# A change to a kernel

A Trainium2 kernel in raw Bass for eight cores. Each change is traced through the code before it is run; then its result is given, and at the end why.

## The inputs

From the reference program:

~~~python
kernel_name = 'mk_seq_postln_d1_jaxref_1024_c28d5e'
def setup_inputs(seed: int = 0):
    np.random.seed(seed)
    _w = jnp.asarray
    def _L0_attn_setup():
        import jax, jax.numpy as jnp
        import numpy as np
        DIM = 1024
        B, S = (4, 4096)
        key = jax.random.key(seed)
        ks = jax.random.split(key, 8)
        scale = 1.0 / np.sqrt(DIM)
        x = jax.random.normal(ks[0], (B, S, DIM), dtype=jnp.float32)
        Wk = jax.random.normal(ks[1], (DIM, DIM), dtype=jnp.float32) * scale
        Wv = jax.random.normal(ks[2], (DIM, DIM), dtype=jnp.float32) * scale
        Wr = jax.random.normal(ks[3], (DIM, DIM), dtype=jnp.float32) * scale
        Wo = jax.random.normal(ks[4], (DIM, DIM), dtype=jnp.float32) * scale
        time_decay = jax.random.normal(ks[5], (DIM,), dtype=jnp.float32) * 0.01 - 5.0
        time_first = jax.random.normal(ks[6], (DIM,), dtype=jnp.float32) * 0.01
        return {'x': x, 'Wk': Wk, 'Wv': Wv, 'Wr': Wr, 'Wo': Wo, 'time_decay': time_decay, 'time_first': time_first}
    _L0_attn_in = _L0_attn_setup()
    def _L0_ffn_setup():
        import jax, jax.numpy as jnp
        import numpy as np
        IN_F = 1024
        OUT_F = 1024
        N_EXPERTS = 8
        TOP_K = 2
        key = jax.random.key(seed)
        ks = jax.random.split(key, 5)
        scale_in = 1.0 / np.sqrt(IN_F)
        x = jax.random.normal(ks[0], (4, 2048, IN_F), dtype=jnp.float32)
        W_experts = jax.random.uniform(ks[1], (N_EXPERTS, OUT_F, IN_F), jnp.float32, -scale_in, scale_in)
        b_experts = jax.random.uniform(ks[2], (N_EXPERTS, OUT_F), jnp.float32, -scale_in, scale_in)
        W_router = jax.random.uniform(ks[3], (N_EXPERTS, IN_F), jnp.float32, -scale_in, scale_in)
        b_router = jax.random.uniform(ks[4], (N_EXPERTS,), jnp.float32, -scale_in, scale_in)
        return {'x': x, 'W_experts': W_experts, 'b_experts': b_experts, 'W_router': W_router, 'b_router': b_router}
    _L0_ffn_in = _L0_ffn_setup()
    _d = {
        "L0_attn_x": _L0_attn_in["x"],
        "L0_attn_Wk": _L0_attn_in["Wk"],
        "L0_attn_Wv": _L0_attn_in["Wv"],
        "L0_attn_Wr": _L0_attn_in["Wr"],
        "L0_attn_Wo": _L0_attn_in["Wo"],
        "L0_attn_time_decay": _L0_attn_in["time_decay"],
        "L0_attn_time_first": _L0_attn_in["time_first"],
        "L0_ffn_W_experts": _L0_ffn_in["W_experts"],
        "L0_ffn_b_experts": _L0_ffn_in["b_experts"],
        "L0_ffn_W_router": _L0_ffn_in["W_router"],
        "L0_ffn_b_router": _L0_ffn_in["b_router"],
    }
    _x0 = _d["L0_attn_x"]
    _d["L0_attn_x"] = jax.random.normal(jax.random.fold_in(jax.random.key(seed), 1), (8, 2048, 1024), dtype=_x0.dtype)
    del _x0
    return _d
~~~

## The kernel

This version passes the check below. Parts that the changes do not touch are left out, as marked.

~~~python
import numpy as np
import concourse.bass as bass
import concourse.mybir as mybir
from concourse.bass_utils import run_bass_kernel_spmd
from contextlib import ExitStack
F32 = mybir.dt.float32
BF16 = mybir.dt.bfloat16
I32 = mybir.dt.int32
AF = mybir.ActivationFunctionType
ALU = mybir.AluOpType
AX = mybir.AxisListType
T = 2048
D = 1024
DC = 8
NE = 8
NCH = 4
TT = 16
GT = (8, 4, 4)
G0 = (0, 8, 12)
EARLY = 9
NT = 39
REACH = (23, 31, NT)
TD = 11
TL = 4
EPS = 1e-5
W0 = 16512
SEQ = [(c, ec) for c in (0, 1) for ec in range(DC)] + [(2, ec) for ec in range(5)]
for _ec in range(3):
    SEQ += [(3, _ec), (2, _ec + 5)]
SEQ += [(3, ec) for ec in range(3, DC)]
POS = {unit: u for u, unit in enumerate(SEQ)}
def build_nc():
    nc = bass.Bass("TRN2", target_bir_lowering=False)
    xh = nc.dram_tensor("xh", [NCH, 4, 128, 1024], F32, kind="ExternalInput").ap()
    xt = nc.dram_tensor("xt", [T, D], F32, kind="ExternalInput").ap()
    wp = nc.dram_tensor("wp", [DC, 3, 128, 1024], F32, kind="ExternalInput").ap()
    wo = nc.dram_tensor("wo", [D, D], F32, kind="ExternalInput").ap()
    we = nc.dram_tensor("we", [NE, D, D], F32, kind="ExternalInput").ap()
    wrt = nc.dram_tensor("wrt", [128, DC * NE], F32, kind="ExternalInput").ap()
    brt = nc.dram_tensor("brt", [128, NE], F32, kind="ExternalInput").ap()
    bex = nc.dram_tensor("bex", [NE, D], F32, kind="ExternalInput").ap()
    td = nc.dram_tensor("td", [128, DC], F32, kind="ExternalInput").ap()
    tf = nc.dram_tensor("tf", [128, DC], F32, kind="ExternalInput").ap()
    out = nc.dram_tensor("out", [T, D], F32, kind="ExternalOutput").ap()
    xs_d = nc.dram_tensor("xs_d", [NT * 128, D], BF16).ap()
    ys_d = nc.dram_tensor("ys_d", [NT * 128, D], BF16).ap()
    with ExitStack() as outer:
        def osb(name, shape, dt=F32, st=outer):
            return st.enter_context(nc.sbuf_tensor(name, shape, dt))
        def sem(name):
            return outer.enter_context(nc.semaphore(name))
# ... lines 52 to 54 left out
        W = [osb(f"W{dc}", [128, NE * 1024], BF16) for dc in range(DC)]
        X1 = osb("X1", [128, TT * 1024], BF16)
        ident = osb("ident", [128, 128], BF16)
# ... lines 58 to 110 left out
        xr = [osb(f"xr{i}", [128, 1024], F32, ph1) for i in range(3)]
        x1T = osb("x1T", [128, 1024], BF16, ph1)
        wob = osb("wob", [128, DC * 1024], BF16, ph1)
        ph1.close()
        xsT = [osb(f"xsT{i}", [128, 1024], BF16) for i in range(4)]
        yb = [osb(f"yb{i}", [128, 1024], BF16) for i in range(2)]
        g1b = [osb(f"g1b{i}", [128, 1024], BF16) for i in range(3)]
        g2b = [osb(f"g2b{i}", [128, 1024], BF16) for i in range(3)]
        bexb = osb("bexb", [NE, D], BF16)
        gT = osb("gT", [NE, 1024], BF16)
        with ExitStack() as ph2:
            cmpB = osb("cmpB", [128, 30 * 32], BF16, ph2)
        z = [osb(f"z{i}", [128, 1024]) for i in range(3)]
        psR = outer.enter_context(nc.psum_tensor("psR", [128, 512], F32))
        psY = outer.enter_context(nc.psum_tensor("psY", [128, 1024], F32))
        with ExitStack() as q1:
            psT = q1.enter_context(nc.psum_tensor("psT", [128, 1024], BF16))
        psB = outer.enter_context(nc.psum_tensor("psB", [128, 512], F32))
        with ExitStack() as q2:
            psP = [q2.enter_context(nc.psum_tensor(f"psP{i}", [128, 512], F32)) for i in range(4)]
        pr = [outer.enter_context(nc.psum_tensor(f"pr{i}", [128, 1024], F32)) for i in range(2)]
        ring = [psY] + pr
        d_small = sem("d_small")
        d_wrt, d_bex, d_wo = sem("d_wrt"), sem("d_bex"), sem("d_wo")
# ... lines 135 to 138 left out
        d_xr = [sem(f"d_xr{i}") for i in range(3)]
        d_zero = sem("d_zero")
        d_sc = [sem(f"d_sc{g}") for g in range(3)]
        d_xs = [sem(f"d_xs{i}") for i in range(4)]
        d_ys = [sem(f"d_ys{i}") for i in range(2)]
        d_g1 = [sem(f"d_g1_{i}") for i in range(3)]
        d_g2 = [sem(f"d_g2_{i}") for i in range(3)]
        d_gt = [sem(f"d_gt{i}") for i in range(TL)]
        d_out = [sem(f"d_out{i}") for i in range(3)]
        d_outt = sem("d_outt")
        zero_done = sem("zero_done")
        iota_done, consts_done = sem("iota_done"), sem("consts_done")
        lam_done, decay_done = sem("lam_done"), sem("decay_done")
        pe_v, pe_k, pe_r = sem("pe_v"), sem("pe_k"), sem("pe_r")
        v_ev, kv_done, th_ev, attn_done = sem("v_ev"), sem("kv_done"), sem("th_ev"), sem("attn_done")
        dve_step, act_step = sem("dve_step"), sem("act_step")
        pe_y, y_done, ln_done, x1_done = sem("pe_y"), sem("y_done"), sem("ln_done"), sem("x1_done")
        pe_tp, x1T_ev, pe_rt = sem("pe_tp"), sem("x1T_ev"), sem("pe_rt")
        sel_done, pe_rank, slot_done, te_done = sem("sel_done"), sem("pe_rank"), sem("slot_done"), sem("te_done")
        dl_done, ex_done, gate_done = sem("dl_done"), sem("ex_done"), sem("gate_done")
        pe_fm, yb_ev = sem("pe_fm"), sem("yb_ev")
        pe_gt, gT_ev, pe_bia, bia_done = sem("pe_gt"), sem("gT_ev"), sem("pe_bia"), sem("bia_done")
        dg_done, pe_sum = sem("dg_done"), sem("pe_sum")
        z1_done, z_done, ln2_done, o_done = sem("z1_done"), sem("z_done"), sem("ln2_done"), sem("o_done")
        def xcol(c, dc):
            o = 7 * 1024 + dc % 2 * 512
            return W[c % 2 * 4 + dc // 2][:, o:o + 512]
        def fbuf(j):
            return pr[j % 2] if j < 8 else ring[(j - 8) % 3]
        def wcol(ec, kind, dc):
            n = ec * 3 + kind
            o = (4 + n // 8) * 1024 + dc * 128
            return W[n % 8][:, o:o + 128]
        def dcol_of(i, k):
            o = ((i - TD) * 2 + k) * 128
            return X1[:, o:o + 128]
        block = outer.enter_context(nc.Block())
        @block.gpsimd
        def _(g):
            def xpiece(c, i, s):
                g.dma_start(out=W[c % 2 * 4 + i][:, 7 * 1024:8 * 1024], in_=xh[c, i, :, :]).then_inc(s, 16)
            def wblock(ec, kind):
                n = ec * 3 + kind
                o = (4 + n // 8) * 1024
                g.dma_start(out=W[n % 8][:, o:o + 1024], in_=wp[ec, kind, :, :]).then_inc(d_w[n], 16)
            def expert(e, dcs=range(DC)):
                for dc in dcs:
                    g.dma_start(out=W[dc][:, e * 1024:(e + 1) * 1024],
                                in_=we[e, dc * 128:(dc + 1) * 128, :]).then_inc(d_we[e], 16)
# ... lines 188 to 206 left out
            g.dma_start(out=wrt_sb[:], in_=wrt[:, :]).then_inc(d_wrt, 16)
            g.wait_ge(pe_r, 8)
            for i in range(4):
                xpiece(2, i, d_x[2])
            expert(0)
            expert(1)
            g.wait_ge(pe_r, 16)
            for i in range(4):
                xpiece(3, i, d_x[3])
            expert(2)
            expert(3)
            def scatter(tiles, s):
                for t in tiles:
                    for k in range(2):
                        g.indirect_dma_start(
                            out=xs_d,
                            out_offset=bass.IndirectOffsetOnAxis(ap=slot[:, k * TT + t:k * TT + t + 1], axis=0),
                            in_=X1[:, t * 1024:(t + 1) * 1024], in_offset=None).then_inc(s, 16)
            def over_block(n):
                g.wait_ge((pe_v, pe_k, pe_r)[n % 3], POS[3, n // 3] + 1)
                expert(4 + n // 8, (n % 8,))
            for n in range(9):
                over_block(n)
            g.wait_ge(pe_r, POS[2, 7] + 1)
            expert(7, range(4))
            for n in range(9, 15):
                over_block(n)
            g.wait_ge(d_zero, 16)
            g.wait_ge(slot_done, 1)
            g.wait_ge(x1_done, GT[0])
            scatter(range(0, 2), d_sc[0])
            for n in range(15, 18):
# ... lines 239 to 243 left out
            for n in range(21, 24):
                over_block(n)
            g.wait_ge(pe_r, 32)
            expert(7, range(4, 8))
            scatter(range(6, 8), d_sc[0])
            for grp in (1, 2):
                g.wait_ge(slot_done, grp + 1)
                g.wait_ge(x1_done, G0[grp] + GT[grp])
                scatter(range(G0[grp], G0[grp] + GT[grp]), d_sc[grp])
            g.dma_start(out=bexb[:], in_=bex[:, :]).then_inc(d_bex, 16)
            def gather(t, k, dst, s):
                rows = REACH[(t >= 8) + (t >= 12)] * 128
                g.indirect_dma_start(
                    out=dst[:], out_offset=None, in_=ys_d[0:rows, :],
                    in_offset=bass.IndirectOffsetOnAxis(ap=slot[:, k * TT + t:k * TT + t + 1], axis=0)
                ).then_inc(s, 16)
            def stored(grp):
                for i in range(2):
                    g.wait_ge(d_ys[i], 16 * len(range(i, REACH[grp], 2)))
            stored(0)
            for t in range(TD):
                if t == G0[1]:
                    stored(1)
                    gather(TD, 0, g1b[2], d_g1[2])
                    gather(TD, 1, g2b[2], d_g2[2])
                if t >= 2:
                    g.wait_ge(z_done, t - 1)
                gather(t, 0, g1b[t % 2], d_g1[t % 2])
# ... lines 272 to 277 left out
        def _(t):
            te_reg = t.alloc_register("te_reg")
            def unit(u):
                c, ec = SEQ[u]
                for kind in range(3):
                    done = (pe_v, pe_k, pe_r)[kind]
                    n = 3 * u + kind
                    if c == 0:
                        t.wait_ge(d_w[ec * 3 + kind], 16)
                    if c and ec == 0 and kind == 0:
                        t.wait_ge(d_x[c], 64)
                    if n >= 4:
                        t.wait_ge((v_ev, kv_done, th_ev)[(n - 4) % 3], (n - 4) // 3 + 1)
                    for dc in range(DC):
                        if n == 0 and dc % 2 == 0:
                            t.wait_ge(d_x0[dc // 2], 16)
                        ins = t.matmul(psP[n % 4][:, :], wcol(ec, kind, dc), xcol(c, dc),
                                       start=(dc == 0), stop=(dc == DC - 1))
                    ins.then_inc(done, 1)
# ... lines 297 to 317 left out
            def otr(i):
                t.wait_ge(x1_done, i + 1)
                if i == 0:
                    t.wait_ge(consts_done, 1)
                else:
                    t.wait_ge(x1T_ev, i)
                for dc in range(DC):
                    ins = t.transpose(psT[:, dc * 128:(dc + 1) * 128],
                                      X1[:, i * 1024 + dc * 128:i * 1024 + (dc + 1) * 128], ident[:])
                ins.then_inc(pe_tp, 1)
            def ort(i):
                t.wait_ge(x1T_ev, i + 1)
                if i == 0:
                    t.wait_ge(d_wrt, 16)
                if i == 8:
                    t.wait_ge(slot_done, 1)
                if i == 12:
                    t.wait_ge(sel_done, 2)
                for dc in range(DC):
                    ins = t.matmul(psR[:, i * 8:(i + 1) * 8], x1T[:, dc * 128:(dc + 1) * 128],
                                   wrt_sb[:, dc * 8:(dc + 1) * 8], start=(dc == 0), stop=(dc == DC - 1))
                ins.then_inc(pe_rt, 1)
            def rank(grp):
                nt = GT[grp]
                n, o = nt * 8, 128
                t.wait_ge(sel_done, grp + 1)
                if grp:
                    t.wait_ge(slot_done, grp)
                ps = psY if grp else psR
                if grp == 1:
                    t.wait_ge(y_done, TT)
                t.matmul(ps[:, o:o + n], low_q[:], selb[:, 0:n], start=True, stop=False)
                t.matmul(ps[:, o:o + n], sum_q[:], incb[:, 0:n], start=False, stop=True)
                t.matmul(ps[:, 256:264], sum_q[:], bass.AP(incb, nt - 1, [[64, 128], [nt, 8]]),
                         start=True, stop=True).then_inc(pe_rank, 1)
            def fmm(j):
                if j == 0:
                    for e in range(NE):
                        t.wait_ge(d_we[e], 16 * DC)
                    t.wait_ge(te_done, 1)
                if j == EARLY:
                    t.wait_ge(te_done, 2)
                t.load(te_reg, te[0:1, j:j + 1])
                col = t.snap(te_reg, min_val=0, max_val=7 * 1024)
                t.wait_ge(d_xs[j % 4], 16 * (j // 4 + 1))
                if j < 2:
                    t.wait_ge(y_done, 14 + j)
                elif j < 8:
                    t.wait_ge(yb_ev, j - 1)
                elif j == 8:
                    t.wait_ge(slot_done, 3)
                else:
                    t.wait_ge(yb_ev, j - 2)
                ps = fbuf(j)
                for dc in range(DC):
                    if j == 2 and dc == 4:
                        ort(15)
                    for h in range(2):
                        ins = t.matmul(ps[:, h * 512:(h + 1) * 512], xsT[j % 4][:, dc * 128:(dc + 1) * 128],
                                       W[dc][:, bass.ds(col + 512 if h else col, 512)],
                                       start=(dc == 0), stop=(dc == DC - 1))
                ins.then_inc(pe_fm, 1)
                for v in (col, col + 512):
                    for dc in range(DC):
                        t.free_register(t.to_reg(v * 2 + (W0 + dc * 16384)))
                    t.free_register(t.to_reg(v * 2))
                t.free_register(t.to_reg(col + 512))
                t.free_register(t.to_reg(col))
            def gtr(b):
                t.wait_ge(gate_done, (1, 3)[b])
                if b == 0:
                    t.wait_ge(x1T_ev, TT)
                else:
                    t.wait_ge(bia_done, 8)
                for k in range(8):
                    i = b * 8 + k
                    grp = (i >= 8) + (i >= 12)
                    nt = GT[grp]
                    src = bass.AP(gd[grp], i - G0[grp], [[8 * nt, 128], [nt, 8]])
                    ins = t.transpose(psT[0:8, k * 128:(k + 1) * 128], src, ident[:])
                ins.then_inc(pe_gt, 1)
            def bias(i):
                t.wait_ge(gT_ev, i // 8 + 1)
                if i == 0:
                    t.wait_ge(d_bex, 16)
                    t.wait_ge(slot_done, 3)
                else:
                    t.wait_ge(bia_done, i)
                for h, ps in ((0, psB), (1, psR)):
                    ins = t.matmul(ps[:, :], gT[:, i % 8 * 128:(i % 8 + 1) * 128], bexb[:, h * 512:(h + 1) * 512],
                                   start=True, stop=True)
                ins.then_inc(pe_bia, 1)
            def total(i):
                n = i - TD
                t.wait_ge(dg_done, n + 1)
                t.wait_ge(gT_ev, 2)
                if n < 3:
                    t.wait_ge(yb_ev, NT - 2 + n)
                else:
                    t.wait_ge(o_done, i - 2)
                ps = fbuf(NT + n)
                for h in range(2):
                    hs = slice(h * 512, (h + 1) * 512)
                    t.matmul(ps[:, hs], ident[:], X1[:, i * 1024 + h * 512:i * 1024 + (h + 1) * 512],
                             start=True, stop=False)
                    t.matmul(ps[:, hs], gT[:, i % 8 * 128:(i % 8 + 1) * 128], bexb[:, hs], start=False, stop=False)
                if i == TD:
                    t.wait_ge(d_g1[2], 16)
                    t.wait_ge(d_g2[2], 16)
                    rows = (g1b[2], g2b[2])
                else:
                    t.wait_ge(d_gt[i - TT + TL], 32)
                    rows = gt[i - TT + TL]
                for k in range(2):
                    for h in range(2):
                        hs = slice(h * 512, (h + 1) * 512)
                        ins = t.matmul(ps[:, hs], dcol_of(i, k), rows[k][:, hs], start=False, stop=(k == 1))
                ins.then_inc(pe_sum, 1)
            for u in range(24):
                unit(u)
# ... lines 438 to 475 left out
            for j in range(NT):
                fmm(j)
                if j == 0:
                    rank(1)
                    ort(13)
                    otr(14)
                if j == 1:
                    ort(14)
                    otr(15)
                if j == 3:
                    rank(2)
                if j == 5:
                    gtr(0)
                if 8 <= j < 16:
                    bias(j - 8)
                if j == 17:
                    gtr(1)
                if 19 <= j < 19 + TD - 8:
                    bias(j - 11)
            for i in range(TD, TT):
                total(i)
        @block.vector
        def _(v):
            nstep = 0
            def step(ins):
                nonlocal nstep
                nstep += 1
                ins.then_inc(dve_step, 1)
                v.wait_ge(dve_step, nstep)
            def ts(o, i, s1, op0, s2=None, op1=None):
                if op1 is None:
                    return v.tensor_scalar(out=o, in0=i, scalar1=s1, scalar2=None, op0=op0)
                return v.tensor_scalar(out=o, in0=i, scalar1=s1, scalar2=s2, op0=op0, op1=op1)
            def tt(o, a, b, op):
                return v.tensor_tensor(out=o, in0=a, in1=b, op=op)
            def unit(u):
                c, ec = SEQ[u]
                b = u % 2
                v.wait_ge(v_ev, u + 1)
                v.wait_ge(pe_k, u + 1)
                if u:
                    v.wait_ge(attn_done, u)
                tt(kv[:], psP[(3 * u + 1) % 4][:, :], vb[b][:], ALU.mult).then_inc(kv_done, 1)
                if c == 0:
                    v.memset(st[:, 0:1], 0.0)
                else:
                    v.tensor_copy(out=st[:, 0:1], in_=carry[:, ec:ec + 1])
                v.wait_ge(kv_done, u + 1)
                step(v.tensor_tensor_scan(out=st[:, 1:513], data0=bass.AP(dcol, ec, [[DC, 128], [0, 512]]),
                                          data1=kv[:], initial=0.0 if c == 0 else carry[:, ec:ec + 1],
                                          op0=ALU.mult, op1=ALU.add))
                if c < NCH - 1:
                    v.tensor_copy(out=carry[:, ec:ec + 1], in_=st[:, 512:513])
                step(v.scalar_tensor_tensor(out=kv[:], in0=kv[:], scalar=eucol[:, ec:ec + 1],
                                            in1=st[:, 0:512], op0=ALU.mult, op1=ALU.add))
                v.wait_ge(th_ev, u + 1)
                v.scalar_tensor_tensor(
                    out=bass.AP(X1, c * 4096 + ec * 128, [[TT * 1024, 128], [1024, 4], [1, 128]]),
                    in0=th[b][:].rearrange("p (i t) -> p i t", i=4), scalar=1.0,
                    in1=kv[:].rearrange("p (i t) -> p i t", i=4),
                    op0=ALU.add, op1=ALU.mult).then_inc(attn_done, 1)
            def moments(src, k, mv, neg, done):
                b = k % 2
                v.bn_stats(out=bns[:, b * 12:b * 12 + 6], in_=src[:, 0:512])
                step(v.bn_stats(out=bns[:, b * 12 + 6:b * 12 + 12], in_=src[:, 512:1024]))
                step(v.bn_aggr(out=mv[:, 2 * k:2 * k + 2], in_=bns[:, b * 12:b * 12 + 12]))
                ts(neg[:, k:k + 1], mv[:, 2 * k:2 * k + 1], -1.0, ALU.mult).then_inc(done, 1)
            def norm(i):
                ps = psY if i < 12 else ring[(i - 12) % 3]
                y = xr[i % 3]
                v.wait_ge(pe_y, i + 1)
                v.wait_ge(d_xr[i % 3], 16 * (i // 3 + 1))
                tt(y[:], ps[:, :], y[:], ALU.add).then_inc(y_done, 1)
                v.wait_ge(y_done, i + 1)
                moments(y, i, mv1, neg1, ln_done)
            def views(grp):
                nt = GT[grp]
                def et(buf, o=0):
                    return bass.AP(buf, o, [[buf.shape[1], 128], [nt, 8], [1, nt]])
                def te_(buf, o=0):
                    return bass.AP(buf, o, [[buf.shape[1], 128], [1, nt], [nt, 8]])
                def per_tile(buf):
                    return bass.AP(buf, G0[grp], [[buf.shape[1], 128], [0, 8], [1, nt]])
                def per_exp(buf, o=0):
                    return bass.AP(buf, o, [[buf.shape[1], 128], [1, 8], [0, nt]])
                return nt, et, te_, per_tile, per_exp
            def pairs(grp, src):
                nt = GT[grp]
                n = nt * 8
                both = bass.AP(rf, G0[grp], [[2 * TT, 128], [TT, 2], [1, nt]])
                step(tt(rcc[:, 0:2 * n].rearrange("p (k n) -> p k n", k=2),
                        oh[grp][:].rearrange("p (k n) -> p k n", k=2),
                        bass.AP(src, 0, [[src.shape[1], 128], [0, 2], [1, n]]), ALU.mult))
                step(v.reduce_sum(out=both, in_=bass.AP(rcc, 0, [[128, 128], [n, 2], [1, nt], [nt, 8]]), axis=AX.X))
                return both
            def top2(grp):
                nt, et, te_, per_tile, per_exp = views(grp)
                t0 = G0[grp]
                own = slice(t0, t0 + nt)
                n = nt * 8
                o = oh[grp]
                v.wait_ge(pe_rt, t0 + nt)
                step(tt(et(lg[grp]), bass.AP(psR, t0 * 8, [[512, 128], [1, 8], [8, nt]]), per_exp(brt_sb), ALU.add))
                for k, src, m in ((0, lg[grp], mx1), (1, rcb, mx2)):
                    if k:
                        step(v.scalar_tensor_tensor(out=rcb[:, 0:n], in0=o[:, 0:n], scalar=-1e30,
                                                    in1=lg[grp][:, 0:n], op0=ALU.mult, op1=ALU.add))
                    step(v.reduce_max(out=m[:, own], in_=te_(src), axis=AX.X))
                    step(tt(et(rca), et(src), per_tile(m), ALU.is_equal))
                    step(tt(et(rca), et(rca), per_exp(eidx), ALU.mult))
                    step(v.tensor_reduce(out=rf[:, own], in_=te_(rca), axis=AX.X, op=ALU.min))
                    step(tt(et(o, k * n), et(rca), per_tile(rf), ALU.is_equal))
                step(tt(selb[:, 0:n], o[:, 0:n], o[:, n:2 * n], ALU.add))
                v.tensor_tensor_scan(out=incb[:, 0:n], data0=seg[grp][:, 0:n], data1=selb[:, 0:n],
                                     initial=0.0, op0=ALU.mult, op1=ALU.add).then_inc(sel_done, 1)
# ... lines 591 to 642 left out
            def experts(j0, j1, ns):
                js = slice(j0, j1)
                nj = j1 - j0
                cmpb = cmpA if j0 == 0 else cmpB
                cj = bass.AP(cmpb, 0, [[cmpb.shape[1], 1], [ns, nj], [1, ns]])
                step(tt(cj, bass.AP(jidx, j0, [[NT, 1], [1, nj], [0, ns]]),
                        bass.AP(cend, 0, [[32, 1], [0, nj], [1, ns]]), ALU.is_ge))
                step(v.reduce_sum(out=tec[:, js], in_=cj, axis=AX.X))
                step(ts(tec[:, js], tec[:, js], ns - 1.0, ALU.min))
                for k in range(ns - 8, 0, -8):
                    step(ts(teh[:, js], tec[:, js], float(k), ALU.is_ge, -8.0, ALU.mult))
                    step(tt(tec[:, js], tec[:, js], teh[:, js], ALU.add))
                ts(te[:, js], tec[:, js], 1024.0, ALU.mult).then_inc(te_done, 1)
            def below(grp):
                nt, et, te_, per_tile, per_exp = views(grp)
                tt(et(rca), et(lg[grp]), per_tile(mx1), ALU.subtract).then_inc(dl_done, 1)
            def gates(grp):
                nt, et, te_, per_tile, per_exp = views(grp)
                own = slice(G0[grp], G0[grp] + nt)
                n = nt * 8
                v.wait_ge(ex_done, grp + 1)
                step(v.reduce_sum(out=den[:, own], in_=te_(rcb), axis=AX.X))
                step(v.reciprocal(out=den[:, own], in_=den[:, own]))
                step(tt(et(rcb), et(rcb), per_tile(den), ALU.mult))
                both = pairs(grp, rcb)
                v.tensor_copy(out=bass.AP(gate, G0[grp], [[2 * TT, 128], [TT, 2], [1, nt]]), in_=both)
                tt(gd[grp][:, 0:n], rcc[:, 0:n], rcc[:, n:2 * n], ALU.add).then_inc(gate_done, 1)
            def bias(i):
                v.wait_ge(pe_bia, i + 1)
                if i in G0[:2]:
                    v.wait_ge(d_sc[i // 8], 32 * GT[i // 8])
                for h, ps in ((0, psB), (1, psR)):
                    o = i * 1024 + h * 512
                    ins = tt(X1[:, o:o + 512], ps[:, :], X1[:, o:o + 512], ALU.add)
                ins.then_inc(bia_done, 1)
            def combine(i):
                zi = z[i % 3]
                if i >= 3:
                    v.wait_ge(d_out[i % 3], 16 * (i // 3))
                if i == 0:
                    v.wait_ge(bia_done, TD)
                v.wait_ge(d_g1[i % 2], 16 * (i // 2 + 1))
                v.scalar_tensor_tensor(out=zi[:], in0=g1b[i % 2][:], scalar=gate[:, i:i + 1],
                                       in1=X1[:, i * 1024:(i + 1) * 1024],
                                       op0=ALU.mult, op1=ALU.add).then_inc(z1_done, 1)
                v.wait_ge(z1_done, i + 1)
                v.wait_ge(d_g2[i % 2], 16 * (i // 2 + 1))
                v.scalar_tensor_tensor(out=zi[:], in0=g2b[i % 2][:], scalar=gate[:, TT + i:TT + i + 1], in1=zi[:],
                                       op0=ALU.mult, op1=ALU.add).then_inc(z_done, 1)
                v.wait_ge(z_done, i + 1)
                moments(zi, i, mv2, neg2, ln2_done)
            def diagonals(i):
                for k in range(2):
                    ins = ts(dcol_of(i, k), ident[:], gate[:, k * TT + i:k * TT + i + 1], ALU.mult)
                ins.then_inc(dg_done, 1)
            v.memset(sum_q[:], 1.0 / 128)
            v.memset(one32[:], 1.0)
            v.memset(eps[:], EPS)
            v.memset(seg[0][:], 1.0)
            v.memset(seg[1][:], 1.0)
            v.memset(X1[:, 15 * 1024:16 * 1024], 0.0).then_inc(zero_done, 1)
            step(v.memset(carry[:], 0.0))
            v.memset(bass.AP(seg[0], 0, [[64, 128], [8, 8]]), 0.0)
            v.memset(bass.AP(seg[1], 0, [[32, 128], [4, 8]]), 0.0)
# ... lines 707 to 710 left out
            v.wait_ge(decay_done, 1)
            for u in range(32):
                if u == POS[3, 0]:
                    v.wait_ge(d_zero, 16)
                    v.wait_ge(d_small, 48)
                unit(u)
                if 8 <= u < 24 and u % 2:
                    norm(u // 2 - 4)
                if u == 26:
                    top2(0)
                if u == 28:
                    slots(0)
                    experts(0, EARLY, 8)
                    below(0)
                if u == 29:
                    gates(0)
                if 27 <= u < 31:
                    norm(u - 19)
            norm(12)
            norm(13)
            top2(1)
# ... lines 732 to 737 left out
            for grp in (1, 2):
                below(grp)
                gates(grp)
            for i in range(TD):
                bias(i)
            for i in range(TD):
                combine(i)
# ... lines 745 to 747 left out
            for i in range(TD, TT):
                v.wait_ge(pe_sum, i - TD + 1)
                moments(fbuf(NT + i - TD), i, mv2, neg2, ln2_done)
        @block.scalar
        def _(s):
            nstep = 0
            def step(ins):
                nonlocal nstep
                nstep += 1
                ins.then_inc(act_step, 1)
                s.wait_ge(act_step, nstep)
# ... lines 759 to 765 left out
            def vcopy(u):
                s.wait_ge(pe_v, u + 1)
                if u >= 2:
                    s.wait_ge(kv_done, u - 1)
                s.activation(out=vb[u % 2][:], in_=psP[3 * u % 4][:, :], func=AF.Copy,
                             scale=0.5).then_inc(v_ev, 1)
            def rgate(u):
                s.wait_ge(pe_r, u + 1)
                if u >= 2:
                    s.wait_ge(attn_done, u - 1)
                s.activation(out=th[u % 2][:], in_=psP[(3 * u + 2) % 4][:, :], func=AF.Tanh,
                             scale=0.5).then_inc(th_ev, 1)
            def scale_shift(i, mv, neg, rs, nm, lc):
                step(s.activation(out=lnv[:, lc + i:lc + i + 1], in_=mv[:, 2 * i + 1:2 * i + 2], func=AF.Ln, bias=eps[:, 0:1]))
                step(s.activation(out=rs[:, i:i + 1], in_=lnv[:, lc + i:lc + i + 1], func=AF.Exp, scale=-0.5))
                step(s.activation(out=nm[:, i:i + 1], in_=neg[:, i:i + 1], func=AF.Identity, scale=rs[:, i:i + 1]))
            def apply(i):
                s.wait_ge(ln_done, i + 1)
                scale_shift(i, mv1, neg1, rs1, nm1, 0)
                s.activation(out=X1[:, i * 1024:(i + 1) * 1024], in_=xr[i % 3][:], func=AF.Identity,
                             scale=rs1[:, i:i + 1], bias=nm1[:, i:i + 1]).then_inc(x1_done, 1)
            def x1t(i):
                s.wait_ge(pe_tp, i + 1)
                if i:
                    s.wait_ge(pe_rt, i)
                s.copy(out=x1T[:], in_=psT[:, :]).then_inc(x1T_ev, 1)
            def ysb(j):
                s.wait_ge(pe_fm, j + 1)
                if j == 0:
                    s.wait_ge(x1_done, TT)
                if j >= 2:
                    s.wait_ge(d_ys[j % 2], 16 * (j // 2))
                s.copy(out=yb[j % 2][:], in_=fbuf(j)[:, :]).then_inc(yb_ev, 1)
            def store(i):
                s.wait_ge(o_done, i + 1)
                s.dma_start(out=out[i * 128:(i + 1) * 128, :], in_=z[i % 3][:]).then_inc(d_out[i % 3], 16)
            def final(i):
                s.wait_ge(ln2_done, i + 1)
                scale_shift(i, mv2, neg2, rs2, nm2, TT)
                dst = z[i % 3] if i < TD else zt[i - TD]
                src = z[i % 3] if i < TD else fbuf(NT + i - TD)
                s.activation(out=dst[:], in_=src[:, :], func=AF.Identity,
                             scale=rs2[:, i:i + 1], bias=nm2[:, i:i + 1]).then_inc(o_done, 1)
                if 1 <= i <= TD:
                    store(i - 1)
            def ex(grp):
                n = GT[grp] * 8
                s.wait_ge(dl_done, grp + 1)
                s.activation(out=rcb[:, 0:n], in_=rca[:, 0:n], func=AF.Exp).then_inc(ex_done, 1)
            def gtc(b):
                s.wait_ge(pe_gt, b + 1)
                s.copy(out=gT[:], in_=psT[0:8, :]).then_inc(gT_ev, 1)
            def applied(i):
                s.preload_act_table_set("natural_log_exp_and_others")
                apply(i)
                s.preload_act_table_set("exp_and_others")
            for u in range(32):
                vcopy(u)
                if u == 6:
                    s.wait_ge(zero_done, 1)
                    s.dma_start(out=xs_d[EARLY * 128:NT * 128, :].rearrange("(j p) d -> p j d", p=128),
                                in_=bass.AP(X1, 15 * 1024, [[TT * 1024, 128], [0, NT - EARLY], [1, 1024]])
                                ).then_inc(d_zero, 16)
                if 12 <= u <= 24 and u % 2 == 0:
                    x1t(u // 2 - 6)
                if 10 <= u <= 24 and u % 2 == 0:
# ... lines 832 to 835 left out
                    x1t(u - 22)
                if u >= 28:
                    applied(u - 20)
                if u == 29:
                    ex(0)
                rgate(u)
            s.preload_act_table_set("natural_log_exp_and_others")
# ... lines 843 to 846 left out
            x1t(12)
            x1t(13)
            apply(14)
            x1t(14)
            apply(15)
            x1t(15)
            nf = 0
            for j in range(NT):
                ysb(j)
                if j in (6, 7):
                    ex(j - 5)
                if j in (5, 17):
                    gtc((j - 5) // 12)
                if j in (26, 27, 29, 30, 31, 33, 34, 35, 37, 38):
                    final(nf)
                    nf += 1
            for i in range(nf, TT):
                final(i)
        @block.sync
        def _(sy):
            sy.dma_start(out=td_sb[:], in_=td[:, :]).then_inc(d_small, 16)
            sy.dma_start(out=tf_sb[:], in_=tf[:, :]).then_inc(d_small, 16)
            sy.dma_start(out=brt_sb[:], in_=brt[:, :]).then_inc(d_small, 16)
            sy.wait_ge(pe_r, 4)
            for i in range(TT):
                if i >= 3:
                    sy.wait_ge(x1_done, i - 2)
                sy.dma_start(out=xr[i % 3][:], in_=xt[i * 128:(i + 1) * 128, :]).then_inc(d_xr[i % 3], 16)
            def load(j):
                if j == 0:
                    sy.wait_ge(attn_done, 32)
                    sy.wait_ge(d_sc[0], 32 * GT[0])
                if j == EARLY:
                    sy.wait_ge(d_sc[1], 32 * GT[1])
                    sy.wait_ge(d_sc[2], 32 * GT[2])
                if j >= 4:
                    sy.wait_ge(pe_fm, j - 3)
                sy.dma_start_transpose(out=xsT[j % 4][:].rearrange("p (dc n) -> p dc n", dc=DC),
                                       in_=xs_d[j * 128:(j + 1) * 128, :]).then_inc(d_xs[j % 4], 16)
            for j in range(4):
                load(j)
            for j in range(NT):
                sy.wait_ge(yb_ev, j + 1)
                sy.dma_start(out=ys_d[j * 128:(j + 1) * 128, :], in_=yb[j % 2][:]).then_inc(d_ys[j % 2], 16)
                if j + 4 < NT:
                    load(j + 4)
            for i in range(TD, TT):
                sy.wait_ge(o_done, i + 1)
                sy.dma_start(out=out[i * 128:(i + 1) * 128, :], in_=zt[i - TD][:]).then_inc(d_outt, 16)
            for i in range(3):
                sy.wait_ge(d_out[i], 16 * len(range(i, TD, 3)))
            sy.wait_ge(d_outt, 16 * (TT - TD))
    return nc
_NC_CACHE = None
def kernel(L0_attn_x, L0_attn_Wk, L0_attn_Wv, L0_attn_Wr, L0_attn_Wo,
# ... lines 902 to 904 left out
    B = L0_attn_x.shape[0]
    assert L0_attn_x.shape == (8, T, D)
    def blocks(w):
        return np.asarray(w, np.float32).reshape(DC, 128, DC, 128).transpose(0, 3, 2, 1).reshape(DC, 128, 1024)
# ... lines 909 to 927 left out
    if _NC_CACHE is None:
        _NC_CACHE = build_nc()
# ... lines 930 to 933 left out
~~~

## The check

Each version is built for the chip and then run in the instruction-level simulator with its race detector on. The run must end, and the outputs must be finite and agree with the reference within bounds. A version can fail by a data race, a semaphore race, a deadlock, NaN or inf, wrong values, a read of memory that it has not written, or a refusal by the build. The simulator fills memory that was never written with NaN and refuses most reads of bytes that still belong to an earlier tile.

## Change 1, to the kernel above

~~~diff
--- before.py
+++ after.py
@@ -22,6 +22,7 @@
 REACH = (23, 31, NT)
 TD = 11
 TL = 4
+PT = (29, 31, 33, 35, 37)
 EPS = 1e-5
 W0 = 16512
 SEQ = [(c, ec) for c in (0, 1) for ec in range(DC)] + [(2, ec) for ec in range(5)]
@@ -114,8 +115,9 @@
         ph1.close()
         xsT = [osb(f"xsT{i}", [128, 1024], BF16) for i in range(4)]
         yb = [osb(f"yb{i}", [128, 1024], BF16) for i in range(2)]
-        g1b = [osb(f"g1b{i}", [128, 1024], BF16) for i in range(3)]
-        g2b = [osb(f"g2b{i}", [128, 1024], BF16) for i in range(3)]
+        g1b = [osb(f"g1b{i}", [128, 1024], BF16) for i in range(2)]
+        g2b = [osb(f"g2b{i}", [128, 1024], BF16) for i in range(2)]
+        rows = [osb(f"rows{i}", [128, 1024], BF16) for i in range(2)]
         bexb = osb("bexb", [NE, D], BF16)
         gT = osb("gT", [NE, 1024], BF16)
         with ExitStack() as ph2:
@@ -141,8 +143,10 @@
         d_sc = [sem(f"d_sc{g}") for g in range(3)]
         d_xs = [sem(f"d_xs{i}") for i in range(4)]
         d_ys = [sem(f"d_ys{i}") for i in range(2)]
-        d_g1 = [sem(f"d_g1_{i}") for i in range(3)]
-        d_g2 = [sem(f"d_g2_{i}") for i in range(3)]
+        d_g1 = [sem(f"d_g1_{i}") for i in range(2)]
+        d_g2 = [sem(f"d_g2_{i}") for i in range(2)]
+        d_rows = [sem(f"d_rows{i}") for i in range(2)]
+        pe_xt, xt_ev = sem("pe_xt"), sem("xt_ev")
         d_gt = [sem(f"d_gt{i}") for i in range(TL)]
         d_out = [sem(f"d_out{i}") for i in range(3)]
         d_outt = sem("d_outt")
@@ -163,6 +167,8 @@
         def xcol(c, dc):
             o = 7 * 1024 + dc % 2 * 512
             return W[c % 2 * 4 + dc // 2][:, o:o + 512]
+        def turned(j):
+            return len([i for i in range(j % 4, j + 1, 4) if i not in PT])
         def fbuf(j):
             return pr[j % 2] if j < 8 else ring[(j - 8) % 3]
         def wcol(ec, kind, dc):
@@ -214,7 +220,7 @@
             for i in range(4):
                 xpiece(3, i, d_x[3])
             expert(2)
-            expert(3)
+            expert(3, range(7))
             def scatter(tiles, s):
                 for t in tiles:
                     for k in range(2):
@@ -229,9 +235,10 @@
                 over_block(n)
             g.wait_ge(pe_r, POS[2, 7] + 1)
             expert(7, range(4))
+            g.wait_ge(d_zero, 16)
+            expert(3, (7,))
             for n in range(9, 15):
                 over_block(n)
-            g.wait_ge(d_zero, 16)
             g.wait_ge(slot_done, 1)
             g.wait_ge(x1_done, GT[0])
             scatter(range(0, 2), d_sc[0])
@@ -250,7 +257,9 @@
                 g.wait_ge(slot_done, grp + 1)
                 g.wait_ge(x1_done, G0[grp] + GT[grp])
                 scatter(range(G0[grp], G0[grp] + GT[grp]), d_sc[grp])
-            g.dma_start(out=bexb[:], in_=bex[:, :]).then_inc(d_bex, 16)
+                if grp == 1:
+                    g.wait_ge(pe_rt, TT)
+                    g.dma_start(out=bexb[:], in_=bex[:, :]).then_inc(d_bex, 16)
             def gather(t, k, dst, s):
                 rows = REACH[(t >= 8) + (t >= 12)] * 128
                 g.indirect_dma_start(
@@ -261,11 +270,9 @@
                 for i in range(2):
                     g.wait_ge(d_ys[i], 16 * len(range(i, REACH[grp], 2)))
             stored(0)
-            for t in range(TD):
+            for t in range(TD + 1):
                 if t == G0[1]:
                     stored(1)
-                    gather(TD, 0, g1b[2], d_g1[2])
-                    gather(TD, 1, g2b[2], d_g2[2])
                 if t >= 2:
                     g.wait_ge(z_done, t - 1)
                 gather(t, 0, g1b[t % 2], d_g1[t % 2])
@@ -359,7 +366,10 @@
                     t.wait_ge(te_done, 2)
                 t.load(te_reg, te[0:1, j:j + 1])
                 col = t.snap(te_reg, min_val=0, max_val=7 * 1024)
-                t.wait_ge(d_xs[j % 4], 16 * (j // 4 + 1))
+                if j in PT:
+                    t.wait_ge(xt_ev, PT.index(j) + 1)
+                else:
+                    t.wait_ge(d_xs[j % 4], 16 * turned(j))
                 if j < 2:
                     t.wait_ge(y_done, 14 + j)
                 elif j < 8:
@@ -370,8 +380,10 @@
                     t.wait_ge(yb_ev, j - 2)
                 ps = fbuf(j)
                 for dc in range(DC):
-                    if j == 2 and dc == 4:
-                        ort(15)
+                    if j < 3 and dc == 4:
+                        ort(13 + j)
+                    if j < 2 and dc == 4:
+                        otr(14 + j)
                     for h in range(2):
                         ins = t.matmul(ps[:, h * 512:(h + 1) * 512], xsT[j % 4][:, dc * 128:(dc + 1) * 128],
                                        W[dc][:, bass.ds(col + 512 if h else col, 512)],
@@ -383,6 +395,16 @@
                     t.free_register(t.to_reg(v * 2))
                 t.free_register(t.to_reg(col + 512))
                 t.free_register(t.to_reg(col))
+            def xtr(m):
+                t.wait_ge(d_rows[m % 2], 16 * (m // 2 + 1))
+                if m == 0:
+                    t.wait_ge(bia_done, TT)
+                else:
+                    t.wait_ge(xt_ev, m)
+                for dc in range(DC):
+                    ins = t.transpose(psT[:, dc * 128:(dc + 1) * 128], rows[m % 2][:, dc * 128:(dc + 1) * 128],
+                                      ident[:])
+                ins.then_inc(pe_xt, 1)
             def gtr(b):
                 t.wait_ge(gate_done, (1, 3)[b])
                 if b == 0:
@@ -409,29 +431,29 @@
                 ins.then_inc(pe_bia, 1)
             def total(i):
                 n = i - TD
-                t.wait_ge(dg_done, n + 1)
-                t.wait_ge(gT_ev, 2)
+                t.wait_ge(bia_done, TT)
                 if n < 3:
                     t.wait_ge(yb_ev, NT - 2 + n)
                 else:
                     t.wait_ge(o_done, i - 2)
-                ps = fbuf(NT + n)
                 for h in range(2):
                     hs = slice(h * 512, (h + 1) * 512)
-                    t.matmul(ps[:, hs], ident[:], X1[:, i * 1024 + h * 512:i * 1024 + (h + 1) * 512],
+                    t.matmul(fbuf(NT + n)[:, hs], ident[:], X1[:, i * 1024 + h * 512:i * 1024 + (h + 1) * 512],
                              start=True, stop=False)
-                    t.matmul(ps[:, hs], gT[:, i % 8 * 128:(i % 8 + 1) * 128], bexb[:, hs], start=False, stop=False)
+            def add(i):
+                n = i - TD
+                t.wait_ge(dg_done, n + 1)
                 if i == TD:
-                    t.wait_ge(d_g1[2], 16)
-                    t.wait_ge(d_g2[2], 16)
-                    rows = (g1b[2], g2b[2])
+                    t.wait_ge(d_g1[i % 2], 16 * (i // 2 + 1))
+                    t.wait_ge(d_g2[i % 2], 16 * (i // 2 + 1))
+                    got = (g1b[i % 2], g2b[i % 2])
                 else:
                     t.wait_ge(d_gt[i - TT + TL], 32)
-                    rows = gt[i - TT + TL]
+                    got = gt[i - TT + TL]
                 for k in range(2):
                     for h in range(2):
                         hs = slice(h * 512, (h + 1) * 512)
-                        ins = t.matmul(ps[:, hs], dcol_of(i, k), rows[k][:, hs], start=False, stop=(k == 1))
+                        ins = t.matmul(fbuf(NT + n)[:, hs], dcol_of(i, k), got[k][:, hs], start=False, stop=(k == 1))
                 ins.then_inc(pe_sum, 1)
             for u in range(24):
                 unit(u)
@@ -477,23 +499,25 @@
                 fmm(j)
                 if j == 0:
                     rank(1)
-                    ort(13)
-                    otr(14)
-                if j == 1:
-                    ort(14)
-                    otr(15)
                 if j == 3:
                     rank(2)
                 if j == 5:
                     gtr(0)
-                if 8 <= j < 16:
-                    bias(j - 8)
-                if j == 17:
+                if 10 <= j < 18:
+                    bias(j - 10)
+                if j == 18:
                     gtr(1)
-                if 19 <= j < 19 + TD - 8:
+                if 19 <= j < 27:
                     bias(j - 11)
-            for i in range(TD, TT):
+                if j + 2 in PT:
+                    xtr(PT.index(j + 2))
+            for i in range(TD, TD + 3):
                 total(i)
+            for i in range(TD, TD + 3):
+                add(i)
+            for i in range(TD + 3, TT):
+                total(i)
+                add(i)
         @block.vector
         def _(v):
             nstep = 0
@@ -669,8 +693,9 @@
                 tt(gd[grp][:, 0:n], rcc[:, 0:n], rcc[:, n:2 * n], ALU.add).then_inc(gate_done, 1)
             def bias(i):
                 v.wait_ge(pe_bia, i + 1)
-                if i in G0[:2]:
-                    v.wait_ge(d_sc[i // 8], 32 * GT[i // 8])
+                if i in G0:
+                    grp = G0.index(i)
+                    v.wait_ge(d_sc[grp], 32 * GT[grp])
                 for h, ps in ((0, psB), (1, psR)):
                     o = i * 1024 + h * 512
                     ins = tt(X1[:, o:o + 512], ps[:, :], X1[:, o:o + 512], ALU.add)
@@ -680,7 +705,7 @@
                 if i >= 3:
                     v.wait_ge(d_out[i % 3], 16 * (i // 3))
                 if i == 0:
-                    v.wait_ge(bia_done, TD)
+                    v.wait_ge(bia_done, TT)
                 v.wait_ge(d_g1[i % 2], 16 * (i // 2 + 1))
                 v.scalar_tensor_tensor(out=zi[:], in0=g1b[i % 2][:], scalar=gate[:, i:i + 1],
                                        in1=X1[:, i * 1024:(i + 1) * 1024],
@@ -700,7 +725,7 @@
             v.memset(eps[:], EPS)
             v.memset(seg[0][:], 1.0)
             v.memset(seg[1][:], 1.0)
-            v.memset(X1[:, 15 * 1024:16 * 1024], 0.0).then_inc(zero_done, 1)
+            v.memset(W[7][:, 3 * 1024:4 * 1024], 0.0).then_inc(zero_done, 1)
             step(v.memset(carry[:], 0.0))
             v.memset(bass.AP(seg[0], 0, [[64, 128], [8, 8]]), 0.0)
             v.memset(bass.AP(seg[1], 0, [[32, 128], [4, 8]]), 0.0)
@@ -711,21 +736,20 @@
             v.wait_ge(decay_done, 1)
             for u in range(32):
                 if u == POS[3, 0]:
-                    v.wait_ge(d_zero, 16)
                     v.wait_ge(d_small, 48)
                 unit(u)
                 if 8 <= u < 24 and u % 2:
                     norm(u // 2 - 4)
                 if u == 26:
                     top2(0)
+                if 27 <= u < 31:
+                    norm(u - 19)
                 if u == 28:
                     slots(0)
                     experts(0, EARLY, 8)
                     below(0)
-                if u == 29:
+                if u == 30:
                     gates(0)
-                if 27 <= u < 31:
-                    norm(u - 19)
             norm(12)
             norm(13)
             top2(1)
@@ -738,7 +762,7 @@
             for grp in (1, 2):
                 below(grp)
                 gates(grp)
-            for i in range(TD):
+            for i in range(TT):
                 bias(i)
             for i in range(TD):
                 combine(i)
@@ -784,6 +808,9 @@
                 scale_shift(i, mv1, neg1, rs1, nm1, 0)
                 s.activation(out=X1[:, i * 1024:(i + 1) * 1024], in_=xr[i % 3][:], func=AF.Identity,
                              scale=rs1[:, i:i + 1], bias=nm1[:, i:i + 1]).then_inc(x1_done, 1)
+                if i + 3 < TT:
+                    s.wait_ge(x1_done, i + 1)
+                    s.dma_start(out=xr[i % 3][:], in_=xt[(i + 3) * 128:(i + 4) * 128, :]).then_inc(d_xr[i % 3], 16)
             def x1t(i):
                 s.wait_ge(pe_tp, i + 1)
                 if i:
@@ -806,8 +833,13 @@
                 src = z[i % 3] if i < TD else fbuf(NT + i - TD)
                 s.activation(out=dst[:], in_=src[:, :], func=AF.Identity,
                              scale=rs2[:, i:i + 1], bias=nm2[:, i:i + 1]).then_inc(o_done, 1)
-                if 1 <= i <= TD:
-                    store(i - 1)
+                if i < TD:
+                    store(i)
+            def xtc(m):
+                j = PT[m]
+                s.wait_ge(pe_xt, m + 1)
+                s.wait_ge(pe_fm, j - 3)
+                s.copy(out=xsT[j % 4][:], in_=psT[:, :]).then_inc(xt_ev, 1)
             def ex(grp):
                 n = GT[grp] * 8
                 s.wait_ge(dl_done, grp + 1)
@@ -821,11 +853,6 @@
                 s.preload_act_table_set("exp_and_others")
             for u in range(32):
                 vcopy(u)
-                if u == 6:
-                    s.wait_ge(zero_done, 1)
-                    s.dma_start(out=xs_d[EARLY * 128:NT * 128, :].rearrange("(j p) d -> p j d", p=128),
-                                in_=bass.AP(X1, 15 * 1024, [[TT * 1024, 128], [0, NT - EARLY], [1, 1024]])
-                                ).then_inc(d_zero, 16)
                 if 12 <= u <= 24 and u % 2 == 0:
                     x1t(u // 2 - 6)
                 if 10 <= u <= 24 and u % 2 == 0:
@@ -836,7 +863,7 @@
                     x1t(u - 22)
                 if u >= 28:
                     applied(u - 20)
-                if u == 29:
+                if u == 30:
                     ex(0)
                 rgate(u)
             s.preload_act_table_set("natural_log_exp_and_others")
@@ -847,17 +874,19 @@
             x1t(12)
             x1t(13)
             apply(14)
+            apply(15)
             x1t(14)
-            apply(15)
             x1t(15)
             nf = 0
             for j in range(NT):
                 ysb(j)
                 if j in (6, 7):
                     ex(j - 5)
-                if j in (5, 17):
-                    gtc((j - 5) // 12)
-                if j in (26, 27, 29, 30, 31, 33, 34, 35, 37, 38):
+                if j in (5, 18):
+                    gtc((j - 5) // 13)
+                if j + 2 in PT:
+                    xtc(PT.index(j + 2))
+                if j in (27, 29, 30, 31, 33, 34, 35, 37, 38):
                     final(nf)
                     nf += 1
             for i in range(nf, TT):
@@ -867,11 +896,14 @@
             sy.dma_start(out=td_sb[:], in_=td[:, :]).then_inc(d_small, 16)
             sy.dma_start(out=tf_sb[:], in_=tf[:, :]).then_inc(d_small, 16)
             sy.dma_start(out=brt_sb[:], in_=brt[:, :]).then_inc(d_small, 16)
-            sy.wait_ge(pe_r, 4)
-            for i in range(TT):
-                if i >= 3:
-                    sy.wait_ge(x1_done, i - 2)
-                sy.dma_start(out=xr[i % 3][:], in_=xt[i * 128:(i + 1) * 128, :]).then_inc(d_xr[i % 3], 16)
+            sy.wait_ge(pe_r, 7)
+            for i in range(3):
+                sy.dma_start(out=xr[i][:], in_=xt[i * 128:(i + 1) * 128, :]).then_inc(d_xr[i], 16)
+            sy.wait_ge(pe_r, 10)
+            sy.wait_ge(zero_done, 1)
+            sy.dma_start(out=xs_d[EARLY * 128:NT * 128, :].rearrange("(j p) d -> p j d", p=128),
+                         in_=bass.AP(W[7], 3 * 1024, [[NE * 1024, 128], [0, NT - EARLY], [1, 1024]])
+                         ).then_inc(d_zero, 16)
             def load(j):
                 if j == 0:
                     sy.wait_ge(attn_done, 32)
@@ -879,6 +911,12 @@
                 if j == EARLY:
                     sy.wait_ge(d_sc[1], 32 * GT[1])
                     sy.wait_ge(d_sc[2], 32 * GT[2])
+                if j in PT:
+                    m = PT.index(j)
+                    if m >= 2:
+                        sy.wait_ge(pe_xt, m - 1)
+                    sy.dma_start(out=rows[m % 2][:], in_=xs_d[j * 128:(j + 1) * 128, :]).then_inc(d_rows[m % 2], 16)
+                    return
                 if j >= 4:
                     sy.wait_ge(pe_fm, j - 3)
                 sy.dma_start_transpose(out=xsT[j % 4][:].rearrange("p (dc n) -> p dc n", dc=DC),
~~~

### Trace

1. The hunks, in order.
- `PT`: five tiles whose transpose moves to the tensor engine.
- SBUF: `g1b`, `g2b` go from 3 to 2 each; `rows` x2 added, so the total is the same six 2 KiB buffers.
- Semaphores: `d_g1`, `d_g2` shrink; `d_rows` x2, `pe_xt`, `xt_ev` added (net +2). `turned` counts DMA transposes.
- gpsimd: `expert(3)` loses dc 7, loaded after `d_zero`; `bexb` load moves between scatters 1 and 2 behind `pe_rt` 16; gathers run t=0..11.
- tensor: `fmm` waits, `ort`/`otr` inside `fmm(0..2)`, `xtr`, `total`/`add` split, all 16 tiles biased, at j=10..26.
- vector: zero source is now W[7] block 3; `d_zero` wait gone; `norm` precedes `slots`; `gates(0)` at u=30.
- scalar: `xr` reloads, `store(i)` after `final(i)`, `xtc`, `gtc(1)` at 18, `apply(15)` before `x1t(14)`.
- sync: three `xr` loads, the zero DMA, `rows` loads.

2. Zero source. `v.memset(W[7][:, 3 * 1024:4 * 1024], 0.0)` touches W[7] block 3. `wcol` uses blocks 4 to 6 (n up to 23) and `xcol` block 7, so neither reads it. Sync waits `zero_done` before the DMA, with partition step NE*1024 = 8192, the row length of W[7]. The only printed later writer is `expert(3, (7,))`, behind `d_zero` 16. `d_we[3]` still totals 7+1 = 8 DMAs, 128. Scatters also stay behind that `d_zero` wait. X1 tile 15 is no longer a source, so the removed vector wait guarded nothing that remains.

3. `xr`. Sync loads tiles 0..2; scalar loads tile i+3 into `xr[i%3]` after `x1_done` i+1. That completion implies `ln_done` i+1, so vector has finished with the buffer. `d_xr[0]` goes 16, 32, ..., each increment issued after the previous one was waited for. Order check: norm(3) at vector u=15 needs apply(0); norm(11) at u=30 needs apply(8), which is `applied(8)` at scalar u=28, needing norm(8) at u=27. No cycle. The lines placing apply(0..7) and apply(12..13) are partly left out.

4. Sync formerly reached `load(0)` only after `x1_done` 13; that wait has gone. Could `xsT`, laid over the closed `ph1` area, land on live data? Formerly the tile 13..15 loads into all three `xr` were issued immediately before `load(0)` with no completion wait, and `x1T` and `wob` were still in use, so in the passing code `xsT` cannot lie on those. What is left is earlier scratch. The vector work of units 0..31, including `gates(0)` at u=30, precedes `attn_done` 32, which `load(0)` waits for. Closed by `sy.wait_ge(attn_done, 32)`.

5. Does `norm(9)` before `slots(0)` hang? norm(9) needs pe_y 10. `ort(8)` waits `slot_done` 1; if it stood before omm(9) there would be a cycle. Scalar's `x1t(u-22)` gives x1t(8) at u=30, after `applied(9)`, which needs norm(9). So in the passing order ort(8) must already follow omm(9). omm and the PE list are left out; the printed scalar order suffices. `ex(0)` at scalar u=30 waits `dl_done` 1 (vector u=28), and `gates(0)` follows unit(30) and norm(11); rca is untouched in between.

6. The tail. fmm(0) at dc 4: ort(13) needs x1T_ev 14, from x1t(13), ahead of apply(14). otr(14) needs x1_done 15. apply(15) before x1t(14) needs norm(15); rank(1) waits `y_done` 16 and slots(1) needs rank(1), so norm(15) cannot stand behind slots(1). fmm(1) then gets x1T_ev 15. The inserted groups use psR and psT, other banks than pr[0]/pr[1], so their start flags clear nothing in the open fmm sums; the Trainium skill states that clearing is per bank and quadrant.

7. `bexb` early. It waits `pe_rt` 16: ort(15) is done, hence x1T, wob and apply(15) too. The lost `slot_done` 3 would matter only for slots scratch beneath bexb, 24 KiB into the area; the layout before `xr` is left out, and `rca`, `lg`, `oh` were already used after that wait. Cycle? ort(15) sits in fmm(2), which needs only `d_sc[0]`; scatter 2 comes later and is needed at load(9). It terminates.

8. psT and psB share a bank, since q1 closes before psB. bias(0..7) run at j=10..17; gtr(1) at 18 waits `bia_done` 8; bias(8) waits gT_ev 2, after gtc(1) read psT. bias(15) is at j=26; xtr(0) after fmm(27) waits `bia_done` 16. Vector finishes all biases before any combine, so that wait does not depend on final. xtr(m) waits xt_ev m, hence xtc has read psT.

9. PT loop. m=0..4 gives d_rows targets 16, 16, 32, 32, 48, with loads m>=2 behind pe_xt m-1: xtr(m-2) has read the buffer. Load(33) comes at sync j=29; xtr(0) followed fmm(27). xtc waits `pe_fm` j-3, so fmm(j-4) has released `xsT[j%4]`; 29, 33, 37 are slot 1, and 31, 35 slot 3. No DMA transpose returns to those slots, and turned(28)=8 equals 28//4+1. fmm(29) waits xt_ev 1, from scalar after ysb(27) and before final(0). The layout [d, row] per dc matches `x1T` from the same kind of transpose, bf16 into psT, which ScalarE may read. `rows` inside `gather` is local and hides nothing needed elsewhere.

10. Scatter against bias. X1 tiles 8 and 12 wait d_sc[1] and d_sc[2] through `if i in G0`. total waits `bia_done` 16. bexb and gT leave total, so nothing is counted twice.

11. Gathers and totals. gather(11) waits z_done 10, so combine(9) released slot 1; its target is 16*6 = 96, from t=1,3,5,7,9,11. fbuf(39),(40),(41) are pr[0], pr[1], psY, released by yb_ev 37, 38, 39. Six open groups sit in six distinct banks. total(14) reuses pr[0] after o_done 12, following add(11).

12. Finals at 27, 29, 30, 31, 33, 34, 35, 37, 38 give 0..8. final(8) needs stored(1), tiles to 30, already through ysb. store(i) waits o_done i+1; eleven stores match sync's closing counts, and combine(3) needs store(0), issued at j=27.

13. No fault followed from the printed lines. The riskiest new access is xtr writing the bank shared with psB; `t.wait_ge(bia_done, TT)` closes it. The remaining doubt is the hidden layout under bexb and the hidden PE order. The forecast is a pass.

Verdict before the run: it passes the check (chance of passing: 85 in 100).

### Result

The version passed the check. It also gave the right result on a Trainium2 chip.

## Why change 1 passed

A near version failed with a data race:

~~~text
RaceCondition: Single-core race (core 0)
WRITE(bexb) without proper synchronization with prior op READ(x1T) which is PE instruction #1326, but this WRITE is only synchronized with PE instructions through #1278. The current op is SDMA packets on SWDGE queue 0 (qPoolDynamic) engines 0,1,2,3,4,5,6,7 (#130 on engine 0).
Prior Instruction I-2109 :  PE Matmult out=[dt.float32@psR_set+120:[[512, 128], [1, 8]]] in=[dt.bfloat16@wrt_sb_set+56:[[64, 128], [1, 8]], dt.bfloat16@x1T_set+896:[[1024, 128], [1, 128]]] start_tensor_calc=False stop_tensor_calc=True tile_size=(128, 128) tile_position=(0, 0)  update:S[pe_rt]++1
[cut]
~~~

From that version to this one:

~~~diff
--- before.py
+++ after.py
@@ -259,4 +259,5 @@
                 scatter(range(G0[grp], G0[grp] + GT[grp]), d_sc[grp])
                 if grp == 1:
+                    g.wait_ge(pe_rt, TT)
                     g.dma_start(out=bexb[:], in_=bex[:, :]).then_inc(d_bex, 16)
             def gather(t, k, dst, s):
~~~

The change moves the `bexb` load from after the last scatter to between scatter groups 1 and 2. There it could most easily have broken, because `bexb` lies over bytes that `x1T` used in the closed `ph1` area. The near version's message names exactly this pair: `WRITE(bexb)` against `READ(x1T)`, a PE matmul into `psR` column 120, that is 15*8, with `update:S[pe_rt]++1`. That is the last matmul of `ort(15)`, which stands inside `fmm(2)` at `dc == 4` both before and after this change.

The waits before the load, `slot_done` 2, `x1_done` 12 and the earlier ones, ordered it only through PE instruction #1278, short of #1326. The one differing line, `g.wait_ge(pe_rt, TT)`, asks for all 16 router groups. Since `ort(15)` makes the sixteenth increment, on its last matmul, every read of `x1T` is complete before the DMA is issued. The rule is in the code and the message: a buffer laid over a closed one whose last reader is on another engine needs a wait or a barrier that covers that reader.

The wait closes no cycle: of the scatter counts `fmm(2)` needs only `d_sc[0]`, and `d_sc[2]` is first needed by `load(9)`. The shared `psT`/`psB` bank is kept apart by `t.wait_ge(bia_done, TT)` in `xtr`.

The trace in hindsight. The forecast was right. Step 7 decided it: it tied the new `pe_rt` wait to `ort(15)` in `fmm(2)` and so to the end of the use of `x1T`, and tested for a cycle. The near version's message shows that `bexb` does overlap `x1T`.

Step 13 ranked the psT/psB bank as the riskiest access; the pair a run shows is `bexb` over `x1T`, so the emphasis was misplaced though its closing line is real.

Steps 3, 5 and 6 rested partly on left-out PE and scalar lines, and steps 4 and 7 on the left-out layout before `xr`. The simulator pass settles those doubts for the checker: no race, no deadlock. On the chip the result was also right. Recounted: `turned(28)` is 8, d_rows targets 16, 16, 32, 32, 48, finals 0..8 in the loop.

To carry over. When a load into a buffer laid over closed scratch is moved earlier, find the scratch's last reader and check that a wait before the load counts its completion.
